# A change to a kernel

A Trainium2 kernel in raw Bass. Each change is traced through the code before it is run; then its result is given, and at the end why.

## The inputs

From the reference program:

~~~python
kernel_name = 'mk_flamingo_gated_d1_seqx_r4_c88f54'
~~~

The reference program's inputs, by name, type and shape:

~~~text
x: float32 [32, 112, 256]
ctx_1024: float32 [32, 375, 256]
g_xattn: float32 [1]
g_ffn: float32 [1]
L0_xattn_Wq: float32 [256, 256]
L0_xattn_bq: float32 [256]
L0_xattn_Wk: float32 [256, 256]
L0_xattn_bk: float32 [256]
L0_xattn_Wv: float32 [256, 256]
L0_xattn_bv: float32 [256]
L0_xattn_Wo: float32 [256, 256]
L0_xattn_bo: float32 [256]
L0_xattn_w1: float32 [64, 3]
L0_xattn_b1: float32 [64]
L0_xattn_w2: float32 [64, 64]
L0_xattn_b2: float32 [64]
L0_xattn_w3: float32 [1, 64]
L0_xattn_b3: float32 [1]
L0_ffn_w_gate: float32 [1024, 256]
L0_ffn_w_up: float32 [1024, 256]
L0_ffn_w_down: float32 [256, 1024]
~~~

## The kernel

This version passes the check below. Parts that the changes do not touch are left out, as marked.

~~~python
import math
from contextlib import ExitStack
import concourse.bass as bass
from concourse import mybir
F32 = mybir.dt.float32
BF16 = mybir.dt.bfloat16
ALU = mybir.AluOpType
ACT = mybir.ActivationFunctionType
AX = mybir.AxisListType
B, SQ, SK, D = 32, 112, 375, 256
H, DK = 16, 16
P = 128
C = D // P
HG = P // DK
KC = 3
KR = SK // KC
VW = 32
F = 1024
FC = F // P
DH = 64
LOG_T_MIN, LOG_T_MAX = math.log(0.1), math.log(10.0)
EPS = 1e-5
ROUND = 1.5 * 2.0 ** 23
FLT_MAX = 3.4028234663852886e38
PARTS = 3
K_STACK = [0, 1, 2, 0, 1, 0]
STACK = len(K_STACK) * DK
MROW = STACK
SLOTS = 8
RING = 4
BACK = 20
LOOP_FROM = 6
TURNS = (B - 2 - LOOP_FROM) // RING
def attention(nc, cst, x_d, ctx_d, qbounce, res, st2):
    es = ExitStack()
    with es:
        def sb(name, shape, dt=F32):
            return es.enter_context(nc.sbuf_tensor(name, shape, dt))
        def ps(name, shape, dt=F32):
            return es.enter_context(nc.psum_tensor(name, shape, dt))
        def sem(name):
            return es.enter_context(nc.semaphore(name))
# ... lines 43 to 49 left out
        ident, identb = sb("ident_sb", [P, P]), sb("identb_sb", [P, P], BF16)
        hmask = sb("hmask_sb", [P, HG])
        tgbo = sb("tgbo", [P, D])
        st1, mv = sb("st1", [SQ, B, 6]), sb("mv", [SQ, B, 2])
        rstd, vpe, sdev = sb("rstd", [SQ, B]), sb("vpe", [SQ, B]), sb("sdev", [SQ, B])
        ctxt = sb("ctxt", [P, RING, C, SK])
        xn, xnt = sb("xn", [SQ, D]), sb("xnt", [P, C, SQ])
# ... lines 57 to 63 left out
        nmp, nmr, nmt = sb("nmp", [SQ, PARTS, H], BF16), sb("nmr", [SQ, H]), sb("nmt", [PARTS * H, SQ], BF16)
# ... lines 65 to 73 left out
        rl, on, onn, ong = sb("rl", [SQ, H]), sb("on", [SQ, D]), sb("onn", [SQ, D]), sb("ong", [SQ, D])
# ... lines 75 to 77 left out
        RIDE, RIDE_M = KC * SQ, (KC + 1) * SQ
        p_o = ps("p_o", [P, H // 4, SQ])
        p_m = ps("p_m", [P, 512])
        s_gate = sem("s_gate")
        s_w, s_x, s_k = sem("s_weights"), sem("s_x_loaded"), sem("s_consts")
        s_ctx = [sem(f"s_ctx{i}") for i in range(RING)]
        s_pre = sem("s_setup_dve")
        s_prp, s_pra = sem("s_setup_pool"), sem("s_setup_act")
        s_xn, s_xt, s_xtc = sem("s_xn"), sem("s_xt"), sem("s_xt_copied")
# ... lines 87 to 95 left out
        s_h1, s_g1, s_h2, s_g2, s_h3, s_lt, s_ltx, s_c = (sem(f"s_mlp_{i}") for i in ("h1", "g1", "h2", "g2", "h3", "logt", "clip", "c"))
# ... lines 97 to 99 left out
        WEIGHTS = 15
        TGBO = 3
        def count(per_batch, n_s, j, extra=0):
            return per_batch * n_s + extra + (RING * per_batch) * j
        def ring_count(per_use, n_s, j, ring=RING):
            return per_use * (n_s // ring + 1) + (RING // ring * per_use) * j
        def pair_count(n_s, j):
            return n_s // 2 + 2 * j
        def held(engine, value):
            return value if isinstance(value, int) else engine.snap(value)
        ORDER = [(0, "K0"), (1, "K1"), (2, "OP"), (3, "H2"), (3, "Q"), (4, "V0"), (5, "V1"), (6, "OB")]
        RIDERS = {0: ["OT"], 1: ["XT", "MT"], 2: ["H1"], 3: ["H3"]}
        def active(piece, n):
            if piece in ("V0", "V1"):
                return 0 <= n < B
            if piece in ("XT", "K0", "K1", "Q"):
                return 0 <= n + 1 < B
            if piece == "MT":
                return 0 <= n - 1 < B
            if piece in ("H1", "H2", "H3"):
                return n % 2 == 0 and 2 <= n <= B
            if piece in ("OT", "OP"):
                return 0 <= n - 4 < B
            return 0 <= n - 3 < B
# ... lines 124 to 135 left out
        def before(piece, n, j):
            names = [q for _, q in ORDER]
            at = names.index(piece)
            while n >= -1:
                at -= 1
                if at < 0:
                    n, at = n - 1, len(names) - 1
                if n >= -1 and active(names[at], n):
                    return emptied(names[at], n, j)
            return None
        def timeline(engine, slot):
            for t in range(-SLOTS, SLOTS * LOOP_FROM):
                slot(t, 0)
            with engine.Fori(0, TURNS) as j:
                for u in range(SLOTS * RING):
                    slot(SLOTS * LOOP_FROM + u, j)
            for t in range(SLOTS * (LOOP_FROM + RING * TURNS), SLOTS * (B + 4)):
                slot(t, 0)
        block = es.enter_context(nc.Block())
        @block.sync
        def _(sp):
            sp.dma_start(res[:, :, :], x_d.rearrange("b s d -> s b d")).then_inc(s_x, 16)
            for i in range(2):
                sp.dma_start(ctxt[:, i], ctx_d[i].rearrange("(c p) k -> p c k", p=P)).then_inc(s_ctx[i], 16)
            for dst, name in ((wq, "wqt"), (wk, "wkt"), (wv, "wvt"), (wo, "wot")):
                sp.dma_start(dst[:, :, :], cst[name].rearrange("(c p) o -> p c o", p=P)).then_inc(s_w, 16)
            for dst, name in ((bq, "bq"), (bk, "bk"), (bv, "bv"), (bo, "bo"), (w2t, "w2t"), (w3b, "w3b"),
                              (b1, "b1"), (b2, "b2"), (b3, "b3"), (gx, "gx")):
                sp.dma_start(dst[:, :], cst[name]).then_inc(s_w, 16)
            sp.dma_start(w1b[:, :, :], cst["w1b"]).then_inc(s_w, 16)
            sp.dma_start(ident[:, :], cst["ident"]).then_inc(s_k, 16)
            sp.dma_start(hmask[:, :], cst["hmask"]).then_inc(s_k, 16)
            def slot(t, j):
                n, p = divmod(t, SLOTS)
                f = n + 1
                if p == 0 and n >= 0 and n + 2 < B:
                    src = ctx_d[held(sp, n + 2 + RING * j)]
                    if n >= 2:
                        sp.wait_ge(s_vmm, count(2, n - 2, j, 2))
                    sp.dma_start(ctxt[:, (n + 2) % RING], src.rearrange("(c p) k -> p c k", p=P)).then_inc(s_ctx[(n + 2) % RING], 16)
                if p == 1 and 0 <= n - 1 < B:
                    b = n - 1
                    sp.wait_ge(s_mtc, count(1, b, j, 1))
                    sp.dma_start(qst[b % RING][MROW:MROW + PARTS], nmt[:, :]).then_inc(s_mrow, 16)
                if p == 4 and f < B:
                    if f >= RING:
                        sp.wait_ge(s_st, count(2 * SLOTS, f - RING, j, 2 * SLOTS))
                        sp.sem_inc(s_gate, 1)
                    sp.wait_ge(s_kp2, count(2, f, j, 2))
                    for i, part in enumerate(K_STACK):
                        for c in range(C):
                            dst = kst[f % RING][i * DK:(i + 1) * DK].rearrange("d (h c) k -> d h c k", c=C)[:, :, c, :]
                            sp.dma_start(dst, kp[:, f % 2, c, part, :]).then_inc(s_kst[f % RING], 16)
                    sp.wait_ge(s_qp2, count(1, f, j, 1))
                    sp.dma_start(qbounce[f % RING].rearrange("r (p c) q -> p r (c q)", c=C),
                                 qp[:, f % 2].rearrange("p r c q -> p r (c q)")).then_inc(s_qd, 16)
                    sp.wait_ge(s_qd, count(16, f, j, 16))
                    for row, first in ((0, 0), (3, 1), (5, 2)):
                        src = qbounce[f % RING][first:PARTS].rearrange("r (d h) q -> (r d) (h q)", d=DK)
                        dst = qst[f % RING][row * DK:(row + PARTS - first) * DK].rearrange("p h q -> p (h q)")
                        sp.dma_start(dst, src).then_inc(s_qst[f % RING], 16)
            timeline(sp, slot)
        @block.gpsimd
        def _(pool):
            for i in range(RING):
                nc.gpsimd.memset(va[i][:, :, :, DK:VW], 1.0).then_inc(s_prp, 1)
                pool.wait_ge(s_prp, 2 * i + 1)
                nc.gpsimd.memset(kst[i][MROW:MROW + PARTS, :, :], 1.0).then_inc(s_prp, 1)
                pool.wait_ge(s_prp, 2 * i + 2)
            def slot(t, j):
                n, p = divmod(t, SLOTS)
                f, m = n + 1, n - 3
                if p == 0 and 0 <= n - 1 < B:
                    b = n - 1
                    src = nm[:, b % RING, :]
                    pool.wait_ge(s_max, count(SLOTS, b, j, SLOTS))
                    if b > 0:
                        pool.wait_ge(s_mt, count(1, b, j))
                    pool.sem_inc(s_gate, 1)
                    nc.gpsimd.tensor_scalar(nmp[:, 0], src, 1.0, 0.0, ALU.mult, ALU.add).then_inc(s_mpx, 1)
                    pool.wait_ge(s_mpx, count(3, b, j, 1))
                    nc.gpsimd.tensor_tensor(nmr[:, :], src, nmp[:, 0], ALU.subtract).then_inc(s_mpx, 1)
                    pool.wait_ge(s_mpx, count(3, b, j, 2))
                    pool.sem_inc(s_gate, 1)
                    nc.gpsimd.tensor_scalar(nmp[:, 1], nmr[:, :], 1.0, 0.0, ALU.mult, ALU.add).then_inc(s_mpx, 1)
                    pool.wait_ge(s_mpx, count(3, b, j, 3))
                    nc.gpsimd.tensor_tensor(nmp[:, 2], nmr[:, :], nmp[:, 1], ALU.subtract).then_inc(s_mp, 1)
                if p in (0, 1) and f < B:
                    c = p
                    pool.wait_ge(s_kr1, count(2, f, j, c + 1))
                    pool.sem_inc(s_gate, 1)
                    nc.gpsimd.tensor_scalar(kp[:, f % 2, c, 1], r1k[:, c], 1.0, 0.0, ALU.mult, ALU.add).then_inc(s_kp1, 1)
                    pool.wait_ge(s_kp1, count(2, f, j, c + 1))
                    nc.gpsimd.tensor_tensor(kp[:, f % 2, c, 2], r1k[:, c], kp[:, f % 2, c, 1], ALU.subtract).then_inc(s_kp2, 1)
                if p == 3 and f < B:
                    pool.wait_ge(s_qr1, count(2, f, j, 2))
                    pool.sem_inc(s_gate, 1)
                    nc.gpsimd.tensor_scalar(qp[:, f % 2, 1], r1q[:, :, :], 1.0, 0.0, ALU.mult, ALU.add).then_inc(s_qp1, 1)
                    pool.wait_ge(s_qp1, count(1, f, j, 1))
                    nc.gpsimd.tensor_tensor(qp[:, f % 2, 0], r1q[:, :, :], qp[:, f % 2, 1], ALU.subtract).then_inc(s_qp2, 1)
                if p == 6 and 0 <= m < B:
                    if m == 0:
                        pool.wait_ge(s_x, 16)
                        pool.wait_ge(s_pre, TGBO)
                    if m > 0:
                        pool.wait_ge(s_x2, count(1, m, j))
                    nc.gpsimd.tensor_tensor(xb[:, :], res[:, m + RING * j, :], tgbo[0:SQ, :], ALU.add).then_inc(s_xb, 1)
                    pool.wait_ge(s_on, count(1, m, j, 1))
                    pool.sem_inc(s_gate, 1)
                    nc.gpsimd.tensor_scalar(onn[:, :], on[:, :], 0.0, -FLT_MAX, ALU.min, ALU.max).then_inc(s_onx, 1)
                    nc.gpsimd.tensor_scalar(on[:, :], on[:, :], FLT_MAX, 0.0, ALU.min, ALU.max).then_inc(s_onx, 1)
                    if m > 0:
                        pool.wait_ge(s_ott, count(1, m, j))
                    pool.wait_ge(s_onx, count(2, m, j, 2))
                    nc.gpsimd.tensor_tensor(ong[:, :], onn[:, :], on[:, :], ALU.add).then_inc(s_ong, 1)
            timeline(pool, slot)
# ... lines 252 to 254 left out
            def chain(ins):
                steps[0] += 1
                ins.then_inc(s_pre, 1)
                dve.wait_ge(s_pre, steps[0])
# ... lines 259 to 315 left out
                    def upto(i):
                        dve.wait_ge(s_fx, 7 * (n // 2 - 1) + i + (7 * 2) * j)
# ... lines 318 to 375 left out
        def _(act):
# ... lines 377 to 380 left out
            def slot(t, j):
# ... lines 382 to 397 left out
                if p == 2 and f < B:
# ... lines 399 to 401 left out
                    for c in range(C):
                        last = nc.scalar.copy(xnt[:, c, :], p_t[c][:, RIDE:RIDE + SQ])
                    last.then_inc(s_xtc, 1)
                if p == 3 and pair:
                    act.wait_ge(s_h2, pair_count(n, j))
                    if n > 2:
                        act.wait_ge(s_h3, pair_count(n, j) - 1)
                    nc.scalar.activation(hid2[:, :], p_m[0:DH, 0:2 * H], ACT.Gelu, bias=b2[:, 0:1]).then_inc(s_g2, 1)
                if 0 <= t - 1 < SLOTS * B:
                    ne, pe_ = divmod(t - 1, SLOTS)
# ... lines 412 to 420 left out
                if 0 <= r < SLOTS * B:
# ... lines 422 to 424 left out
                    for i in range(2):
                        h = 2 * pr + i
                        act.wait_ge(s_st, count(2 * SLOTS, nr, j, h + 1))
                        if h == 0 and nr % 2 == 0:
                            act.wait_ge(s_c, nr // 2 + 1 + 2 * j)
                        nc.scalar.activation(pt[:, (2 * r + i) % 8], p_t[i][0:KR, 0:RIDE].rearrange("k (c q) -> k c q", c=KC), ACT.Exp,
                                             scale=ct[0:KR, nr % RING, h:h + 1]).then_inc(s_e2, 1)
                if p == 2 and pair:
                    act.wait_ge(s_h1, pair_count(n, j))
                    if n > 2:
                        act.wait_ge(s_h2, pair_count(n, j) - 1)
                    nc.scalar.activation(hid1[:, :], p_t[0][0:DH, RIDE:RIDE + 2 * H], ACT.Gelu, bias=b1[:, 0:1]).then_inc(s_g1, 1)
                if p == 3 and pair:
                    act.wait_ge(s_h3, pair_count(n, j))
                    nc.scalar.activation(lt[:, :], p_t[0][:, RIDE:RIDE + 2 * H], ACT.Identity, bias=b3[:, 0:1]).then_inc(s_lt, 1)
                if p == 4 and pair:
                    act.wait_ge(s_ltx, 3 * (n // 2) + 6 * j)
                    r0 = (n - 2) % RING
                    nc.scalar.activation(ct[:, r0:r0 + 2].rearrange("p b h -> p (b h)"), lt2[:, :], ACT.Exp, scale=-1.0).then_inc(s_c, 1)
                if p in (0, 1) and f < B:
                    c = p
# ... lines 446 to 457 left out
                if p == 5 and 0 <= m < B:
                    act.wait_ge(s_pv, count(4, m, j, 4))
                    if m > 0:
                        act.wait_ge(s_ob, count(1, m, j))
                    nc.scalar.copy(oa[:, :, :], p_o[:, :, :]).then_inc(s_oc, 1)
            timeline(act, slot)
        @block.tensor
        def _(pe):
            pe.wait_ge(s_pre, 11)
            def take(piece, n, j):
                free = before(piece, n, j)
                if free is not None:
                    pe.wait_ge(*free)
            def slot(t, j):
                n, p = divmod(t, SLOTS)
                f, m, m4 = n + 1, n - 3, n - 4
                mm = nc.tensor.matmul
                if p == 3 and active("H2", n):
                    take("H2", n, j)
                    pe.wait_ge(s_g1, pair_count(n, j))
                    pe.sem_inc(s_gate, 1)
                    mm(p_m[0:DH, 0:2 * H], w2t[:, :], hid1[:, :], start=True, stop=True).then_inc(s_h2, 1)
                if 0 <= t < SLOTS * B:
                    if p == 0:
# ... lines 482 to 503 left out
                if p == 3 and f < B:
                    take("Q", n, j)
                    pe.wait_ge(s_xtc, count(1, f, j, 1))
                    for c in range(C):
                        for k in range(C):
# ... lines 509 to 527 left out
                if 0 <= r < SLOTS * B:
                    nr, pr = divmod(r, SLOTS)
                    if pr == 0:
                        pe.wait_ge(s_mrow, count(16, nr, j, 16))
                        if nr == 0:
                            pe.wait_ge(s_prp, 2 * RING)
                    for i in range(2):
                        h = 2 * pr + i
# ... lines 536 to 547 left out
                if p == 1 and active("XT", n):
                    pe.wait_ge(s_xn, count(1, f, j, 1))
                    for c in range(C):
                        last = nc.tensor.transpose(p_t[c][:, RIDE:RIDE + SQ], xn[:, c * P:(c + 1) * P], ident[0:SQ, 0:SQ])
                    last.then_inc(s_xt, 1)
                if p == 1 and active("MT", n):
                    pe.wait_ge(s_mp, count(1, n - 1, j, 1))
                    pe.sem_inc(s_gate, 1)
                    nc.tensor.transpose(p_t[0].ap().bitcast(BF16)[0:PARTS * H, 2 * RIDE_M:2 * RIDE_M + SQ], nmp[:, :, :].rearrange("q r h -> q (r h)"),
                                        identb[0:SQ, 0:SQ]).then_inc(s_mt, 1)
                if p == 2 and active("H1", n):
                    pe.wait_ge(s_feat, pair_count(n, j))
# ... lines 560 to 562 left out
                    mm(hp, w1b[0:SQ, 1], nm[:, r0:r0 + 2].rearrange("q b h -> q (b h)"), start=False, stop=False)
                    mm(hp, w1b[0:SQ, 2], fd[:, :], start=False, stop=True).then_inc(s_h1, 1)
                if p == 3 and active("H3", n):
                    pe.wait_ge(s_g2, pair_count(n, j))
                    mm(p_t[0][:, RIDE:RIDE + 2 * H], w3b[:, :], hid2[:, :], start=True, stop=True).then_inc(s_h3, 1)
                g = r - 2
                if 0 <= g < SLOTS * B and g % 2 == 1:
# ... lines 570 to 582 left out
def ffn(nc, cst, res, st2, out_d):
    es = ExitStack()
    with es:
        def sb(name, shape, dt=F32):
            return es.enter_context(nc.sbuf_tensor(name, shape, dt))
        def ps(name, shape, dt=F32):
            return es.enter_context(nc.psum_tensor(name, shape, dt))
        def sem(name):
            return es.enter_context(nc.semaphore(name))
        WC = D * F // P
        wraw = [sb(f"wraw{i}", [P, WC]) for i in range(3)]
        wq8 = [sb(f"wq8_{i}", [P, WC], BF16) for i in range(3)]
        wsum, wtot = sb("wsum", [P, 3]), sb("wtot", [P, 3])
        wscale = sb("wscale", [P, 3])
        ones, identb, ident = sb("ones", [P, P]), sb("identb2", [P, P], BF16), sb("ident2", [P, P])
        gf, tgf, tgd = sb("gf_sb", [P, 1]), sb("tgf", [P, 1]), sb("tgd", [P, 1])
        mv, rstd, vpe, sdev = sb("mv2", [SQ, B, 2]), sb("rstd2", [SQ, B]), sb("vpe2", [SQ, B]), sb("sdev2", [SQ, B])
        xn = [sb(f"fxn{i}", [SQ, D]) for i in range(2)]
        xr = [sb(f"fxr{i}", [SQ, D]) for i in range(2)]
        xq = [sb(f"fxq{i}", [SQ, D], BF16) for i in range(2)]
        xqt = [sb(f"fxqt{i}", [P, C, SQ], BF16) for i in range(2)]
        sc = [sb(f"fsc{i}", [SQ, 12]) for i in range(2)]
        sg = [sb(f"fsg{i}", [SQ, F]) for i in range(2)]
        hh = [sb(f"fh{i}", [SQ, F]) for i in range(2)]
        hr = [sb(f"fhr{i}", [SQ, F]) for i in range(2)]
        hq = [sb(f"fhq{i}", [SQ, F], BF16) for i in range(2)]
        hqt = [sb(f"fhqt{i}", [P, FC, SQ], BF16) for i in range(2)]
        yo = [sb(f"fyo{i}", [SQ, D]) for i in range(2)]
        p_g, p_u = ps("p_g", [P, F]), ps("p_u", [P, F])
        p_xt = ps("p_xt", [P, C, SQ], BF16)
        p_ht = ps("p_ht", [P, FC, SQ], BF16)
        p_y = [ps(f"p_y{i}", [P, 512]) for i in range(2)]
        s_w, s_pre, s_pra, s_prp, s_tot = (sem(f"s_f_{i}") for i in ("weights", "setup_dve", "setup_act", "setup_pool", "wtotals"))
        s_xn, s_sx, s_xr, s_xc, s_xq, s_xt, s_xtc = (sem(f"s_f_{i}") for i in ("xn", "xscale", "xround", "xclip", "xquant", "xt", "xt_copied"))
        s_gu, s_sg, s_h, s_sh, s_hr, s_hc, s_hq = (sem(f"s_f_{i}") for i in ("gateup", "silu", "h", "hscale", "hround", "hclip", "hquant"))
        s_ht, s_htc, s_y, s_yo = (sem(f"s_f_{i}") for i in ("ht", "ht_copied", "down", "y"))
        s_out = [sem("s_f_out0"), sem("s_f_out1")]
        s_gate = sem("s_f_gate")
        block = es.enter_context(nc.Block())
        @block.sync
        def _(sp):
            sp.dma_start(wraw[0][:, :], cst["wgt"].rearrange("(c p) o -> p c o", p=P)).then_inc(s_w, 16)
            sp.dma_start(wraw[1][:, :], cst["wut"].rearrange("(c p) o -> p c o", p=P)).then_inc(s_w, 16)
            sp.dma_start(wraw[2][:, :], cst["wdt"].rearrange("(c p) o -> p c o", p=P)).then_inc(s_w, 16)
            sp.dma_start(ident[:, :], cst["ident"]).then_inc(s_w, 16)
            sp.dma_start(gf[:, :], cst["gf"]).then_inc(s_w, 16)
            with sp.Fori(0, B // 2) as j:
                for i in range(2):
                    sp.wait_ge(s_yo, 2 * j + (i + 1))
                    sp.dma_start(out_d[2 * j + i], yo[i][:, :]).then_inc(s_out[i], 16)
            for i in range(2):
                sp.wait_ge(s_out[i], 16 * (B // 2))
        @block.gpsimd
        def _(pool):
            nc.gpsimd.memset(ones[:, :], 1.0).then_inc(s_prp, 1)
            pool.wait_ge(s_pre, 4)
            for i in range(3):
                nc.gpsimd.tensor_scalar(wraw[i][:, :], wraw[i][:, :], wscale[:, i:i + 1], ROUND, ALU.mult, ALU.add).then_inc(s_prp, 1)
            for i in range(3):
                pool.wait_ge(s_prp, 2 + i)
                nc.gpsimd.tensor_scalar(wraw[i][:, :], wraw[i][:, :], -ROUND, 1.0, ALU.add, ALU.mult).then_inc(s_prp, 1)
            for i in range(3):
                pool.wait_ge(s_prp, 5 + i)
                nc.gpsimd.tensor_scalar(wq8[i][:, :], wraw[i][:, :], 1.0, -1.0, ALU.min, ALU.max).then_inc(s_prp, 1)
            with pool.Fori(0, B // 2) as j:
                for i in range(2):
                    n = 2 * j + i
                    pool.wait_ge(s_xr, n + 1)
                    pool.sem_inc(s_gate, 1)
                    nc.gpsimd.tensor_scalar(xr[i][:, :], xr[i][:, :], ROUND + 127.0, ROUND - 128.0, ALU.min, ALU.max).then_inc(s_xc, 1)
                    pool.wait_ge(s_hr, n + 1)
                    pool.sem_inc(s_gate, 1)
                    nc.gpsimd.tensor_scalar(hr[i][:, :], hr[i][:, :], ROUND + 127.0, ROUND - 128.0, ALU.min, ALU.max).then_inc(s_hc, 1)
        @block.vector
        def _(dve):
            steps = [0]
            def chain(ins):
                steps[0] += 1
                ins.then_inc(s_pre, 1)
                dve.wait_ge(s_pre, steps[0])
            dve.wait_ge(s_w, 80)
            for i in range(3):
                last = nc.vector.tensor_reduce(wsum[:, i:i + 1], wraw[i][:, :], axis=AX.X, op=ALU.add, apply_absolute_value=True)
            chain(last)
            nc.vector.tensor_copy(identb[:, :], ident[:, :])
            dve.wait_ge(s_tot, 1)
            chain(nc.vector.tensor_scalar(wtot[:, :], p_y[0][:, 0:3], 1.0 / (D * F), None, ALU.mult))
            chain(nc.vector.tensor_scalar(wtot[:, :], wtot[:, :], 1e-5, None, ALU.max))
            chain(nc.vector.reciprocal(wscale[:, :], wtot[:, :]))
            dve.wait_ge(s_pra, 1)
            chain(nc.vector.tensor_tensor(tgd[:, :], tgf[:, :], wtot[:, 2:3], ALU.mult))
            for b in range(B):
                last = nc.vector.bn_aggr(mv[:, b], st2[:, b])
            chain(last)
            chain(nc.vector.tensor_scalar(vpe[:, :], mv[:, :, 1], EPS, None, ALU.add))
            dve.wait_ge(s_pra, 2)
            chain(nc.vector.reciprocal(rstd[:, :], sdev[:, :]))
            with dve.Fori(0, B // 2) as j:
                for i in range(2):
                    n = 2 * j + i
                    s = sc[i]
                    nc.vector.tensor_scalar(xn[i][:, :], res[:, n, :], mv[:, n, 0:1], rstd[:, bass.ds(n, 1)], ALU.subtract, ALU.mult).then_inc(s_xn, 1)
                    dve.wait_ge(s_xn, 4 * n + 1)
                    nc.vector.tensor_reduce(s[:, 0:1], xn[i][:, :], axis=AX.X, op=ALU.max, apply_absolute_value=True).then_inc(s_xn, 1)
                    dve.wait_ge(s_xn, 4 * n + 2)
                    nc.vector.tensor_scalar(s[:, 1:2], s[:, 0:1], 1e-5, 1.0 / 127.0, ALU.max, ALU.mult).then_inc(s_xn, 1)
                    dve.wait_ge(s_xn, 4 * n + 3)
                    nc.vector.reciprocal(s[:, 2:3], s[:, 1:2]).then_inc(s_xn, 1)
                    nc.vector.tensor_scalar(s[:, 4:6], wtot[0:SQ, 0:2], s[:, 1:2], None, ALU.mult).then_inc(s_sx, 1)
                    dve.wait_ge(s_xc, n + 1)
                    nc.vector.tensor_scalar(xq[i][:, :], xr[i][:, :], -ROUND, None, ALU.add).then_inc(s_xq, 1)
                    dve.wait_ge(s_xt, n + 1)
                    nc.vector.tensor_copy(xqt[i][:, :, :], p_xt[:, :, :]).then_inc(s_xtc, 1)
                    dve.wait_ge(s_sg, n + 1)
                    nc.vector.scalar_tensor_tensor(out=hh[i][:, :], in0=p_u[0:SQ, :], scalar=s[:, 5:6], in1=sg[i][:, :],
                                                   op0=ALU.mult, op1=ALU.mult).then_inc(s_h, 1)
                    dve.wait_ge(s_h, 3 * n + 1)
                    nc.vector.tensor_reduce(s[:, 6:7], hh[i][:, :], axis=AX.X, op=ALU.max, apply_absolute_value=True).then_inc(s_h, 1)
                    dve.wait_ge(s_h, 3 * n + 2)
                    nc.vector.tensor_scalar(s[:, 7:8], s[:, 6:7], 1e-5, 1.0 / 127.0, ALU.max, ALU.mult).then_inc(s_h, 1)
                    dve.wait_ge(s_h, 3 * n + 3)
                    nc.vector.reciprocal(s[:, 8:9], s[:, 7:8]).then_inc(s_sh, 1)
                    nc.vector.tensor_scalar(s[:, 9:10], tgd[0:SQ, :], s[:, 7:8], None, ALU.mult)
                    dve.wait_ge(s_hc, n + 1)
                    nc.vector.tensor_scalar(hq[i][:, :], hr[i][:, :], -ROUND, None, ALU.add).then_inc(s_hq, 1)
                    dve.wait_ge(s_ht, n + 1)
                    nc.vector.tensor_copy(hqt[i][:, :, :], p_ht[:, :, :]).then_inc(s_htc, 1)
                    dve.wait_ge(s_y, n + 1)
                    dve.wait_ge(s_out[i], 16 * j)
                    nc.vector.scalar_tensor_tensor(out=yo[i][:, :], in0=p_y[i][0:SQ, 0:D], scalar=s[:, 9:10], in1=res[:, n, :],
                                                   op0=ALU.mult, op1=ALU.add).then_inc(s_yo, 1)
        @block.scalar
        def _(act):
            act.wait_ge(s_w, 80)
            nc.scalar.activation(tgf[:, :], gf[:, :], ACT.Tanh).then_inc(s_pra, 1)
            act.wait_ge(s_pre, 7)
            nc.scalar.activation(sdev[:, :], vpe[:, :], ACT.Sqrt).then_inc(s_pra, 1)
            with act.Fori(0, B // 2) as j:
                for i in range(2):
                    n = 2 * j + i
                    act.wait_ge(s_xn, 4 * n + 4)
                    nc.scalar.activation(xr[i][:, :], xn[i][:, :], ACT.Copy, scale=sc[i][:, 2:3], bias=ROUND).then_inc(s_xr, 1)
                    act.wait_ge(s_gu, n + 1)
                    act.wait_ge(s_sx, n + 1)
                    nc.scalar.activation(sg[i][:, :], p_g[0:SQ, :], ACT.Silu, scale=sc[i][:, 4:5]).then_inc(s_sg, 1)
                    act.wait_ge(s_sh, n + 1)
                    nc.scalar.activation(hr[i][:, :], hh[i][:, :], ACT.Copy, scale=sc[i][:, 8:9], bias=ROUND).then_inc(s_hr, 1)
        @block.tensor
        def _(pe):
            pe.wait_ge(s_pre, 1)
            pe.wait_ge(s_prp, 1)
            nc.tensor.matmul(p_y[0][:, 0:3], ones[:, :], wsum[:, :], start=True, stop=True).then_inc(s_tot, 1)
            pe.wait_ge(s_prp, 10)
            pe.wait_ge(s_pre, 2)
            with pe.Fori(0, B // 2) as j:
                for i in range(2):
                    n = 2 * j + i
                    pe.wait_ge(s_xq, n + 1)
                    for c in range(C):
                        last = nc.tensor.transpose(p_xt[:, c, :], xq[i][:, c * P:(c + 1) * P], identb[0:SQ, 0:SQ])
                    last.then_inc(s_xt, 1)
                    pe.wait_ge(s_xtc, n + 1)
                    for w, dst in ((0, p_g), (1, p_u)):
                        for hf in range(2):
                            for k in range(C):
                                last = nc.tensor.matmul(dst[0:SQ, hf * 512:(hf + 1) * 512], xqt[i][:, k, :],
                                                        wq8[w][:, k * F + hf * 512:k * F + (hf + 1) * 512], start=(k == 0), stop=(k == C - 1))
                    last.then_inc(s_gu, 1)
                    pe.wait_ge(s_hq, n + 1)
                    for c in range(FC):
                        last = nc.tensor.transpose(p_ht[:, c, :], hq[i][:, c * P:(c + 1) * P], identb[0:SQ, 0:SQ])
                    last.then_inc(s_ht, 1)
                    pe.wait_ge(s_htc, n + 1)
                    for k in range(FC):
                        last = nc.tensor.matmul(p_y[i][0:SQ, 0:D], hqt[i][:, k, :], wq8[2][:, k * D:(k + 1) * D], start=(k == 0), stop=(k == FC - 1))
                    last.then_inc(s_y, 1)
def gated_block(nc, x_d, ctx_d, cst, out_d):
    qbounce = nc.dram_tensor("qbounce", (RING, PARTS, DK * H, SQ), BF16).ap()
    with nc.sbuf_tensor("res", [SQ, B, D], F32) as res, nc.sbuf_tensor("st2", [SQ, B, 6], F32) as st2:
        attention(nc, cst, x_d, ctx_d, qbounce, res, st2)
        ffn(nc, cst, res, st2, out_d)
def kernel(x, ctx_1024, g_xattn, g_ffn, L0_xattn_Wq, L0_xattn_bq, L0_xattn_Wk, L0_xattn_bk, L0_xattn_Wv, L0_xattn_bv,
# ... lines 765 to 769 left out
    def rows(a, n=P):
        a = np.asarray(a).reshape(-1)
        return np.broadcast_to(a, (n, a.size))
    def by_tile(w):
        w = np.asarray(w)
        return w.reshape(HG, C, DK, -1).transpose(1, 2, 0, 3).reshape(D, -1)
    arrays = {
# ... lines 777 to 786 left out
        "ident": np.eye(P, dtype=np.float32), "hmask": np.tile(np.eye(HG, dtype=np.float32), (DK, 1)),
# ... lines 788 to 790 left out
    aps = {k[:-5]: nc.dram_tensor(k, a.shape, mybir.dt.from_np(a.dtype), kind="ExternalInput").ap() for k, a in arrays.items()}
    out = nc.dram_tensor("out_dram", (B, SQ, D), F32, kind="ExternalOutput").ap()
# ... lines 793 to 795 left out
~~~

## The check

Each version is built for the chip and then run in the instruction-level simulator with its race detector on. The run must end, and the outputs must be finite and agree with the reference within bounds. A version can fail by a data race, a semaphore race, a deadlock, NaN or inf, wrong values, a read of memory that it has not written, or a refusal by the build. The simulator fills memory that was never written with NaN and refuses most reads of bytes that still belong to an earlier tile.

## Change 1, to the kernel above

~~~diff
--- before.py
+++ after.py
@@ -590,6 +590,7 @@
         def sem(name):
             return es.enter_context(nc.semaphore(name))
         WC = D * F // P
+        HF = F // 2
         wraw = [sb(f"wraw{i}", [P, WC]) for i in range(3)]
         wq8 = [sb(f"wq8_{i}", [P, WC], BF16) for i in range(3)]
         wsum, wtot = sb("wsum", [P, 3]), sb("wtot", [P, 3])
@@ -597,165 +598,245 @@
         ones, identb, ident = sb("ones", [P, P]), sb("identb2", [P, P], BF16), sb("ident2", [P, P])
         gf, tgf, tgd = sb("gf_sb", [P, 1]), sb("tgf", [P, 1]), sb("tgd", [P, 1])
         mv, rstd, vpe, sdev = sb("mv2", [SQ, B, 2]), sb("rstd2", [SQ, B]), sb("vpe2", [SQ, B]), sb("sdev2", [SQ, B])
+        nmr = sb("nmr2", [SQ, B])
+        xmax, xsc, xinv, gus = sb("xmax", [SQ, B]), sb("xsc", [SQ, B]), sb("xinv", [SQ, B]), sb("gus", [SQ, B, 2])
+        hmax, hsc, hinv, ysc = sb("hmax", [SQ, B]), sb("hsc", [SQ, B]), sb("hinv", [SQ, B]), sb("ysc", [SQ, B])
         xn = [sb(f"fxn{i}", [SQ, D]) for i in range(2)]
         xr = [sb(f"fxr{i}", [SQ, D]) for i in range(2)]
         xq = [sb(f"fxq{i}", [SQ, D], BF16) for i in range(2)]
         xqt = [sb(f"fxqt{i}", [P, C, SQ], BF16) for i in range(2)]
-        sc = [sb(f"fsc{i}", [SQ, 12]) for i in range(2)]
         sg = [sb(f"fsg{i}", [SQ, F]) for i in range(2)]
         hh = [sb(f"fh{i}", [SQ, F]) for i in range(2)]
         hr = [sb(f"fhr{i}", [SQ, F]) for i in range(2)]
         hq = [sb(f"fhq{i}", [SQ, F], BF16) for i in range(2)]
         hqt = [sb(f"fhqt{i}", [P, FC, SQ], BF16) for i in range(2)]
         yo = [sb(f"fyo{i}", [SQ, D]) for i in range(2)]
-        p_g, p_u = ps("p_g", [P, F]), ps("p_u", [P, F])
+        p_g, p_u = ([ps(f"p_{n}{i}", [P, HF]) for i in range(2)] for n in "gu")
         p_xt = ps("p_xt", [P, C, SQ], BF16)
         p_ht = ps("p_ht", [P, FC, SQ], BF16)
         p_y = [ps(f"p_y{i}", [P, 512]) for i in range(2)]
         s_w, s_pre, s_pra, s_prp, s_tot = (sem(f"s_f_{i}") for i in ("weights", "setup_dve", "setup_act", "setup_pool", "wtotals"))
-        s_xn, s_sx, s_xr, s_xc, s_xq, s_xt, s_xtc = (sem(f"s_f_{i}") for i in ("xn", "xscale", "xround", "xclip", "xquant", "xt", "xt_copied"))
-        s_gu, s_sg, s_h, s_sh, s_hr, s_hc, s_hq = (sem(f"s_f_{i}") for i in ("gateup", "silu", "h", "hscale", "hround", "hclip", "hquant"))
+        s_xn, s_xmx, s_xsc, s_xinv, s_xr, s_xq, s_xt, s_xtc = (sem(f"s_f_{i}") for i in (
+            "xn", "xmax", "xscale", "xinverse", "xround", "xquant", "xt", "xt_copied"))
+        s_g, s_u, s_sg, s_h, s_hmx, s_hsc, s_hinv, s_hr, s_hq = (sem(f"s_f_{i}") for i in (
+            "gated", "up", "silu", "h", "hmax", "hscale", "hinverse", "hround", "hquant"))
         s_ht, s_htc, s_y, s_yo = (sem(f"s_f_{i}") for i in ("ht", "ht_copied", "down", "y"))
         s_out = [sem("s_f_out0"), sem("s_f_out1")]
-        s_gate = sem("s_f_gate")
+        XN, XMAX, XROUND, XT, GU, SILU, MUL, HROUND, HT, HTC, DOWN, OUT = 5, 4, 3, 2, 1, 1, 0, -1, -2, -2, -2, -3
+        FIRST, LAST = -XN, B - OUT
+        FROM = 3
+        TURNS2 = (B - XN - FROM) // 2
+        def timeline(engine, slot):
+            for s in range(FIRST, FROM):
+                slot(s, 0)
+            with engine.Fori(0, TURNS2) as j:
+                for u in range(2):
+                    slot(FROM + u, 2 * j)
+            for s in range(FROM + 2 * TURNS2, LAST):
+                slot(s, 0)
         block = es.enter_context(nc.Block())
         @block.sync
         def _(sp):
-            sp.dma_start(wraw[0][:, :], cst["wgt"].rearrange("(c p) o -> p c o", p=P)).then_inc(s_w, 16)
-            sp.dma_start(wraw[1][:, :], cst["wut"].rearrange("(c p) o -> p c o", p=P)).then_inc(s_w, 16)
-            sp.dma_start(wraw[2][:, :], cst["wdt"].rearrange("(c p) o -> p c o", p=P)).then_inc(s_w, 16)
+            for i, name in enumerate(("wgt", "wut", "wdt")):
+                sp.dma_start(wraw[i][:, :], cst[name].rearrange("(c p) o -> p c o", p=P)).then_inc(s_w, 16)
             sp.dma_start(ident[:, :], cst["ident"]).then_inc(s_w, 16)
             sp.dma_start(gf[:, :], cst["gf"]).then_inc(s_w, 16)
-            with sp.Fori(0, B // 2) as j:
-                for i in range(2):
-                    sp.wait_ge(s_yo, 2 * j + (i + 1))
-                    sp.dma_start(out_d[2 * j + i], yo[i][:, :]).then_inc(s_out[i], 16)
+            def slot(s, o):
+                n = s + OUT
+                if 0 <= n < B:
+                    out = out_d[n + o]
+                    sp.wait_ge(s_yo, n + 1 + o)
+                    sp.dma_start(out, yo[n % 2][:, :]).then_inc(s_out[n % 2], 16)
+            timeline(sp, slot)
             for i in range(2):
                 sp.wait_ge(s_out[i], 16 * (B // 2))
         @block.gpsimd
         def _(pool):
             nc.gpsimd.memset(ones[:, :], 1.0).then_inc(s_prp, 1)
-            pool.wait_ge(s_pre, 4)
-            for i in range(3):
-                nc.gpsimd.tensor_scalar(wraw[i][:, :], wraw[i][:, :], wscale[:, i:i + 1], ROUND, ALU.mult, ALU.add).then_inc(s_prp, 1)
-            for i in range(3):
-                pool.wait_ge(s_prp, 2 + i)
-                nc.gpsimd.tensor_scalar(wraw[i][:, :], wraw[i][:, :], -ROUND, 1.0, ALU.add, ALU.mult).then_inc(s_prp, 1)
-            for i in range(3):
-                pool.wait_ge(s_prp, 5 + i)
-                nc.gpsimd.tensor_scalar(wq8[i][:, :], wraw[i][:, :], 1.0, -1.0, ALU.min, ALU.max).then_inc(s_prp, 1)
-            with pool.Fori(0, B // 2) as j:
-                for i in range(2):
-                    n = 2 * j + i
-                    pool.wait_ge(s_xr, n + 1)
-                    pool.sem_inc(s_gate, 1)
-                    nc.gpsimd.tensor_scalar(xr[i][:, :], xr[i][:, :], ROUND + 127.0, ROUND - 128.0, ALU.min, ALU.max).then_inc(s_xc, 1)
-                    pool.wait_ge(s_hr, n + 1)
-                    pool.sem_inc(s_gate, 1)
-                    nc.gpsimd.tensor_scalar(hr[i][:, :], hr[i][:, :], ROUND + 127.0, ROUND - 128.0, ALU.min, ALU.max).then_inc(s_hc, 1)
         @block.vector
         def _(dve):
-            steps = [0]
-            def chain(ins):
-                steps[0] += 1
+            def chain(ins, value):
                 ins.then_inc(s_pre, 1)
-                dve.wait_ge(s_pre, steps[0])
-            dve.wait_ge(s_w, 80)
-            for i in range(3):
-                last = nc.vector.tensor_reduce(wsum[:, i:i + 1], wraw[i][:, :], axis=AX.X, op=ALU.add, apply_absolute_value=True)
-            chain(last)
-            nc.vector.tensor_copy(identb[:, :], ident[:, :])
-            dve.wait_ge(s_tot, 1)
-            chain(nc.vector.tensor_scalar(wtot[:, :], p_y[0][:, 0:3], 1.0 / (D * F), None, ALU.mult))
-            chain(nc.vector.tensor_scalar(wtot[:, :], wtot[:, :], 1e-5, None, ALU.max))
-            chain(nc.vector.reciprocal(wscale[:, :], wtot[:, :]))
-            dve.wait_ge(s_pra, 1)
-            chain(nc.vector.tensor_tensor(tgd[:, :], tgf[:, :], wtot[:, 2:3], ALU.mult))
+                dve.wait_ge(s_pre, value)
             for b in range(B):
                 last = nc.vector.bn_aggr(mv[:, b], st2[:, b])
-            chain(last)
-            chain(nc.vector.tensor_scalar(vpe[:, :], mv[:, :, 1], EPS, None, ALU.add))
+            chain(last, 1)
+            chain(nc.vector.tensor_scalar(vpe[:, :], mv[:, :, 1], EPS, None, ALU.add), 2)
+            dve.wait_ge(s_pra, 1)
+            chain(nc.vector.reciprocal(rstd[:, :], sdev[:, :]), 3)
+            chain(nc.vector.scalar_tensor_tensor(out=nmr[:, :], in0=mv[:, :, 0], scalar=-1.0, in1=rstd[:, :], op0=ALU.mult, op1=ALU.mult), 4)
+            for i in range(3):
+                dve.wait_ge(s_w, 16 * (i + 1))
+                last = nc.vector.tensor_reduce(wsum[:, i:i + 1], wraw[i][:, :], axis=AX.X, op=ALU.add, apply_absolute_value=True)
+            chain(last, 5)
+            dve.wait_ge(s_tot, 1)
+            chain(nc.vector.tensor_scalar(wtot[:, :], p_y[0][:, 0:3], 1.0 / (D * F), None, ALU.mult), 6)
+            chain(nc.vector.tensor_scalar(wtot[:, :], wtot[:, :], 1e-5, None, ALU.max), 7)
+            chain(nc.vector.reciprocal(wscale[:, :], wtot[:, :]), 8)
+            dve.wait_ge(s_w, 80)
+            nc.vector.tensor_copy(identb[:, :], ident[:, :])
             dve.wait_ge(s_pra, 2)
-            chain(nc.vector.reciprocal(rstd[:, :], sdev[:, :]))
-            with dve.Fori(0, B // 2) as j:
-                for i in range(2):
-                    n = 2 * j + i
-                    s = sc[i]
-                    nc.vector.tensor_scalar(xn[i][:, :], res[:, n, :], mv[:, n, 0:1], rstd[:, bass.ds(n, 1)], ALU.subtract, ALU.mult).then_inc(s_xn, 1)
-                    dve.wait_ge(s_xn, 4 * n + 1)
-                    nc.vector.tensor_reduce(s[:, 0:1], xn[i][:, :], axis=AX.X, op=ALU.max, apply_absolute_value=True).then_inc(s_xn, 1)
-                    dve.wait_ge(s_xn, 4 * n + 2)
-                    nc.vector.tensor_scalar(s[:, 1:2], s[:, 0:1], 1e-5, 1.0 / 127.0, ALU.max, ALU.mult).then_inc(s_xn, 1)
-                    dve.wait_ge(s_xn, 4 * n + 3)
-                    nc.vector.reciprocal(s[:, 2:3], s[:, 1:2]).then_inc(s_xn, 1)
-                    nc.vector.tensor_scalar(s[:, 4:6], wtot[0:SQ, 0:2], s[:, 1:2], None, ALU.mult).then_inc(s_sx, 1)
-                    dve.wait_ge(s_xc, n + 1)
-                    nc.vector.tensor_scalar(xq[i][:, :], xr[i][:, :], -ROUND, None, ALU.add).then_inc(s_xq, 1)
-                    dve.wait_ge(s_xt, n + 1)
-                    nc.vector.tensor_copy(xqt[i][:, :, :], p_xt[:, :, :]).then_inc(s_xtc, 1)
-                    dve.wait_ge(s_sg, n + 1)
-                    nc.vector.scalar_tensor_tensor(out=hh[i][:, :], in0=p_u[0:SQ, :], scalar=s[:, 5:6], in1=sg[i][:, :],
-                                                   op0=ALU.mult, op1=ALU.mult).then_inc(s_h, 1)
-                    dve.wait_ge(s_h, 3 * n + 1)
-                    nc.vector.tensor_reduce(s[:, 6:7], hh[i][:, :], axis=AX.X, op=ALU.max, apply_absolute_value=True).then_inc(s_h, 1)
-                    dve.wait_ge(s_h, 3 * n + 2)
-                    nc.vector.tensor_scalar(s[:, 7:8], s[:, 6:7], 1e-5, 1.0 / 127.0, ALU.max, ALU.mult).then_inc(s_h, 1)
-                    dve.wait_ge(s_h, 3 * n + 3)
-                    nc.vector.reciprocal(s[:, 8:9], s[:, 7:8]).then_inc(s_sh, 1)
-                    nc.vector.tensor_scalar(s[:, 9:10], tgd[0:SQ, :], s[:, 7:8], None, ALU.mult)
-                    dve.wait_ge(s_hc, n + 1)
-                    nc.vector.tensor_scalar(hq[i][:, :], hr[i][:, :], -ROUND, None, ALU.add).then_inc(s_hq, 1)
-                    dve.wait_ge(s_ht, n + 1)
-                    nc.vector.tensor_copy(hqt[i][:, :, :], p_ht[:, :, :]).then_inc(s_htc, 1)
-                    dve.wait_ge(s_y, n + 1)
-                    dve.wait_ge(s_out[i], 16 * j)
-                    nc.vector.scalar_tensor_tensor(out=yo[i][:, :], in0=p_y[i][0:SQ, 0:D], scalar=s[:, 9:10], in1=res[:, n, :],
-                                                   op0=ALU.mult, op1=ALU.add).then_inc(s_yo, 1)
+            chain(nc.vector.tensor_tensor(tgd[:, :], tgf[:, :], wtot[:, 2:3], ALU.mult), 9)
+            for i in range(3):
+                dve.wait_ge(s_pra, 3 + i)
+                chain(nc.vector.tensor_scalar(wq8[i][:, :], wraw[i][:, :], -ROUND, 1.0, ALU.add, ALU.min), 10 + 2 * i)
+                chain(nc.vector.tensor_scalar(wq8[i][:, :], wq8[i][:, :], -1.0, None, ALU.max), 11 + 2 * i)
+            def slot(s, o):
+                n = s + MUL
+                if 0 <= n < B:
+                    for hf in range(2):
+                        dve.wait_ge(s_sg, 2 * n + hf + 1 + 2 * o)
+                        dve.wait_ge(s_u, 2 * n + hf + 1 + 2 * o)
+                        if hf == 0 and n >= 2:
+                            dve.wait_ge(s_hr, n - 1 + o)
+                        nc.vector.scalar_tensor_tensor(out=hh[n % 2][:, hf * HF:(hf + 1) * HF], in0=p_u[hf][0:SQ, :], scalar=gus[:, n + o, 1:2],
+                                                       in1=sg[n % 2][:, hf * HF:(hf + 1) * HF], op0=ALU.mult, op1=ALU.mult).then_inc(s_h, 1)
+                n = s + XMAX
+                if 0 <= n < B:
+                    dve.wait_ge(s_xn, n + 1 + o)
+                    nc.vector.tensor_reduce(xmax[:, bass.ds(n + o, 1)], xn[n % 2][:, :], axis=AX.X, op=ALU.max, apply_absolute_value=True).then_inc(s_xmx, 1)
+                n = s + MUL
+                if 0 <= n < B:
+                    dve.wait_ge(s_h, 2 * n + 2 + 2 * o)
+                    nc.vector.tensor_reduce(hmax[:, bass.ds(n + o, 1)], hh[n % 2][:, :], axis=AX.X, op=ALU.max, apply_absolute_value=True).then_inc(s_hmx, 1)
+                n = s + XMAX
+                if 0 <= n < B:
+                    dve.wait_ge(s_xmx, n + 1 + o)
+                    nc.vector.tensor_scalar(xsc[:, bass.ds(n + o, 1)], xmax[:, bass.ds(n + o, 1)], 1e-5, 1.0 / 127.0, ALU.max, ALU.mult).then_inc(s_xsc, 1)
+                n = s + MUL
+                if 0 <= n < B:
+                    dve.wait_ge(s_hmx, n + 1 + o)
+                    nc.vector.tensor_scalar(hsc[:, bass.ds(n + o, 1)], hmax[:, bass.ds(n + o, 1)], 1e-5, 1.0 / 127.0, ALU.max, ALU.mult).then_inc(s_hsc, 1)
+                n = s + XMAX
+                if 0 <= n < B:
+                    dve.wait_ge(s_xsc, n + 1 + o)
+                    nc.vector.tensor_scalar(gus[:, n + o, :], wtot[0:SQ, 0:2], xsc[:, bass.ds(n + o, 1)], None, ALU.mult)
+                    nc.vector.reciprocal(xinv[:, bass.ds(n + o, 1)], xsc[:, bass.ds(n + o, 1)]).then_inc(s_xinv, 1)
+                n = s + MUL
+                if 0 <= n < B:
+                    dve.wait_ge(s_hsc, n + 1 + o)
+                    nc.vector.tensor_tensor(ysc[:, bass.ds(n + o, 1)], tgd[0:SQ, :], hsc[:, bass.ds(n + o, 1)], ALU.mult)
+                    nc.vector.reciprocal(hinv[:, bass.ds(n + o, 1)], hsc[:, bass.ds(n + o, 1)]).then_inc(s_hinv, 1)
+                n = s + HROUND
+                if 0 <= n < B:
+                    dve.wait_ge(s_hr, n + 1 + o)
+                    if n >= 2:
+                        dve.wait_ge(s_ht, n - 1 + o)
+                    nc.vector.tensor_scalar(hq[n % 2][:, :], hr[n % 2][:, :], -ROUND, 127.0, ALU.add, ALU.min).then_inc(s_hq, 1)
+                n = s + XROUND
+                if 0 <= n < B:
+                    dve.wait_ge(s_xr, n + 1 + o)
+                    if n >= 2:
+                        dve.wait_ge(s_xt, n - 1 + o)
+                    nc.vector.tensor_scalar(xq[n % 2][:, :], xr[n % 2][:, :], -ROUND, 127.0, ALU.add, ALU.min).then_inc(s_xq, 1)
+                n = s + OUT
+                if 0 <= n < B:
+                    dve.wait_ge(s_y, n + 1 + o)
+                    if n >= 2:
+                        dve.wait_ge(s_out[n % 2], 16 * (n // 2) + 8 * o)
+                    nc.vector.scalar_tensor_tensor(out=yo[n % 2][:, :], in0=p_y[n % 2][0:SQ, 0:D], scalar=ysc[:, bass.ds(n + o, 1)],
+                                                   in1=res[:, n + o, :], op0=ALU.mult, op1=ALU.add).then_inc(s_yo, 1)
+            timeline(dve, slot)
         @block.scalar
         def _(act):
+            act.wait_ge(s_pre, 2)
+            nc.scalar.activation(sdev[:, :], vpe[:, :], ACT.Sqrt).then_inc(s_pra, 1)
             act.wait_ge(s_w, 80)
             nc.scalar.activation(tgf[:, :], gf[:, :], ACT.Tanh).then_inc(s_pra, 1)
-            act.wait_ge(s_pre, 7)
-            nc.scalar.activation(sdev[:, :], vpe[:, :], ACT.Sqrt).then_inc(s_pra, 1)
-            with act.Fori(0, B // 2) as j:
-                for i in range(2):
-                    n = 2 * j + i
-                    act.wait_ge(s_xn, 4 * n + 4)
-                    nc.scalar.activation(xr[i][:, :], xn[i][:, :], ACT.Copy, scale=sc[i][:, 2:3], bias=ROUND).then_inc(s_xr, 1)
-                    act.wait_ge(s_gu, n + 1)
-                    act.wait_ge(s_sx, n + 1)
-                    nc.scalar.activation(sg[i][:, :], p_g[0:SQ, :], ACT.Silu, scale=sc[i][:, 4:5]).then_inc(s_sg, 1)
-                    act.wait_ge(s_sh, n + 1)
-                    nc.scalar.activation(hr[i][:, :], hh[i][:, :], ACT.Copy, scale=sc[i][:, 8:9], bias=ROUND).then_inc(s_hr, 1)
+            act.wait_ge(s_pre, 8)
+            for i in range(3):
+                nc.scalar.activation(wraw[i][:, :], wraw[i][:, :], ACT.Copy, scale=wscale[:, i:i + 1], bias=ROUND).then_inc(s_pra, 1)
+            def slot(s, o):
+                n = s + XROUND
+                if 0 <= n < B:
+                    act.wait_ge(s_xinv, n + 1 + o)
+                    if n >= 2:
+                        act.wait_ge(s_xq, n - 1 + o)
+                    nc.scalar.activation(xr[n % 2][:, :], xn[n % 2][:, :], ACT.Copy, scale=xinv[:, bass.ds(n + o, 1)], bias=ROUND).then_inc(s_xr, 1)
+                n = s + XN
+                if 0 <= n < B:
+                    if n >= 2:
+                        act.wait_ge(s_xr, n - 1 + o)
+                    nc.scalar.activation(xn[n % 2][:, :], res[:, n + o, :], ACT.Identity, scale=rstd[:, bass.ds(n + o, 1)],
+                                         bias=nmr[:, bass.ds(n + o, 1)]).then_inc(s_xn, 1)
+                n = s + HROUND
+                if 0 <= n < B:
+                    act.wait_ge(s_hinv, n + 1 + o)
+                    if n >= 2:
+                        act.wait_ge(s_hq, n - 1 + o)
+                    nc.scalar.activation(hr[n % 2][:, :], hh[n % 2][:, :], ACT.Copy, scale=hinv[:, bass.ds(n + o, 1)], bias=ROUND).then_inc(s_hr, 1)
+                n = s + HTC
+                if 0 <= n < B:
+                    act.wait_ge(s_ht, n + 1 + o)
+                    if n >= 2:
+                        act.wait_ge(s_y, n - 1 + o)
+                    nc.scalar.copy(hqt[n % 2][:, :, :], p_ht[:, :, :]).then_inc(s_htc, 1)
+                n = s + XT
+                if 0 <= n < B:
+                    act.wait_ge(s_xt, n + 1 + o)
+                    if n >= 2:
+                        act.wait_ge(s_u, 2 * n - 2 + 2 * o)
+                    nc.scalar.copy(xqt[n % 2][:, :, :], p_xt[:, :, :]).then_inc(s_xtc, 1)
+                n = s + SILU
+                if 0 <= n < B:
+                    for hf in range(2):
+                        act.wait_ge(s_g, 2 * n + hf + 1 + 2 * o)
+                        if n >= 2 and hf == 0:
+                            act.wait_ge(s_h, 2 * n - 2 + 2 * o)
+                        nc.scalar.activation(sg[n % 2][:, hf * HF:(hf + 1) * HF], p_g[hf][0:SQ, :], ACT.Silu, scale=gus[:, n + o, 0:1]).then_inc(s_sg, 1)
+            timeline(act, slot)
         @block.tensor
         def _(pe):
-            pe.wait_ge(s_pre, 1)
+            pe.wait_ge(s_pre, 5)
             pe.wait_ge(s_prp, 1)
             nc.tensor.matmul(p_y[0][:, 0:3], ones[:, :], wsum[:, :], start=True, stop=True).then_inc(s_tot, 1)
-            pe.wait_ge(s_prp, 10)
-            pe.wait_ge(s_pre, 2)
-            with pe.Fori(0, B // 2) as j:
-                for i in range(2):
-                    n = 2 * j + i
-                    pe.wait_ge(s_xq, n + 1)
+            pe.wait_ge(s_pre, 9)
+            def product(dst, wm, lhs, hf):
+                for k in range(C):
+                    last = nc.tensor.matmul(dst[0:SQ, :], lhs[:, k, :], wq8[wm][:, k * F + hf * HF:k * F + (hf + 1) * HF],
+                                            start=(k == 0), stop=(k == C - 1))
+                return last
+            def slot(s, o):
+                n = s + HT
+                if 0 <= n < B:
+                    pe.wait_ge(s_hq, n + 1 + o)
+                    if n > 0:
+                        pe.wait_ge(s_htc, n + o)
+                    for c in range(FC):
+                        last = nc.tensor.transpose(p_ht[:, c, :], hq[n % 2][:, c * P:(c + 1) * P], identb[0:SQ, 0:SQ])
+                    last.then_inc(s_ht, 1)
+                n = s + XT
+                if 0 <= n < B:
+                    pe.wait_ge(s_xq, n + 1 + o)
+                    if n > 0:
+                        pe.wait_ge(s_xtc, n + o)
                     for c in range(C):
-                        last = nc.tensor.transpose(p_xt[:, c, :], xq[i][:, c * P:(c + 1) * P], identb[0:SQ, 0:SQ])
+                        last = nc.tensor.transpose(p_xt[:, c, :], xq[n % 2][:, c * P:(c + 1) * P], identb[0:SQ, 0:SQ])
                     last.then_inc(s_xt, 1)
-                    pe.wait_ge(s_xtc, n + 1)
-                    for w, dst in ((0, p_g), (1, p_u)):
-                        for hf in range(2):
-                            for k in range(C):
-                                last = nc.tensor.matmul(dst[0:SQ, hf * 512:(hf + 1) * 512], xqt[i][:, k, :],
-                                                        wq8[w][:, k * F + hf * 512:k * F + (hf + 1) * 512], start=(k == 0), stop=(k == C - 1))
-                    last.then_inc(s_gu, 1)
-                    pe.wait_ge(s_hq, n + 1)
-                    for c in range(FC):
-                        last = nc.tensor.transpose(p_ht[:, c, :], hq[i][:, c * P:(c + 1) * P], identb[0:SQ, 0:SQ])
-                    last.then_inc(s_ht, 1)
-                    pe.wait_ge(s_htc, n + 1)
+                n = s + GU
+                if 0 <= n < B:
+                    pe.wait_ge(s_xtc, n + 1 + o)
+                    if n == 0:
+                        pe.wait_ge(s_pre, 13)
+                    for hf in range(2):
+                        if n > 0:
+                            pe.wait_ge(s_sg, 2 * n + hf - 1 + 2 * o)
+                        product(p_g[hf], 0, xqt[n % 2], hf).then_inc(s_g, 1)
+                    for hf in range(2):
+                        if n > 0:
+                            pe.wait_ge(s_h, 2 * n + hf - 1 + 2 * o)
+                        product(p_u[hf], 1, xqt[n % 2], hf).then_inc(s_u, 1)
+                n = s + DOWN
+                if 0 <= n < B:
+                    pe.wait_ge(s_htc, n + 1 + o)
+                    if n == 0:
+                        pe.wait_ge(s_pre, 15)
+                    if n >= 2:
+                        pe.wait_ge(s_yo, n - 1 + o)
                     for k in range(FC):
-                        last = nc.tensor.matmul(p_y[i][0:SQ, 0:D], hqt[i][:, k, :], wq8[2][:, k * D:(k + 1) * D], start=(k == 0), stop=(k == FC - 1))
+                        last = nc.tensor.matmul(p_y[n % 2][0:SQ, 0:D], hqt[n % 2][:, k, :], wq8[2][:, k * D:(k + 1) * D], start=(k == 0), stop=(k == FC - 1))
                     last.then_inc(s_y, 1)
+            timeline(pe, slot)
 def gated_block(nc, x_d, ctx_d, cst, out_d):
     qbounce = nc.dram_tensor("qbounce", (RING, PARTS, DK * H, SQ), BF16).ap()
     with nc.sbuf_tensor("res", [SQ, B, D], F32) as res, nc.sbuf_tensor("st2", [SQ, B, 6], F32) as st2:
~~~

### Trace

1. Hunks, in order.
   - `HF = F // 2` = 512.
   - Scalar buffers: `sc` goes; `nmr`, `xmax`, `xsc`, `xinv`, `gus`, `hmax`, `hsc`, `hinv`, `ysc` come, with one column per batch (`gus` has two).
   - `p_g`, `p_u` become two [P, 512] tiles each.
   - Semaphores are renamed and split; `s_gate`, `s_xc`, `s_hc` go.
   - Stage offsets and `timeline` are new: a prologue, a `Fori` of `TURNS2`, and an epilogue.
   - SP stores `yo[n % 2]` by slot.
   - Pool keeps only a memset; weight rounding moves to ACT and DVE.
   - DVE, ACT and PE bodies become skewed slots with `if n >= 2` guards around the reuse waits.

2. Space. SBUF growth is 11 × 32 × 4 = 1408 bytes less the two small `sc` tiles (96 bytes), which is small. PSUM: each `p_g[i]`, `p_u[i]` is 512 × 4 = 2048 bytes, one bank. These four banks replace the earlier two 4096-byte tiles, so the total is unchanged. Each matmul writes 512 fp32 columns, one bank, as the Trainium skill's PSUM page requires.

3. Timeline numbers. `FIRST` = -5, `LAST` = 32 + 3 = 35, `FROM` = 3, `TURNS2` = (32 - 5 - 3)//2 = 12. The prologue is s = -5..2. The loop covers s = 3, 4 with o = 0, 2, ..., 22, hence effective slots 3..26. The epilogue is 27..34. Every batch is covered once. For `OUT`, the loop handles n = 0, 1 plus o, hence batches 0..23; the epilogue handles 24..31. Parity is kept because o is even.

4. Setup. Chain values: 1 `mv`, 2 `vpe`, 3 `rstd`, 4 `nmr`, 5 `wsum`, 6–8 `wtot`/`wscale`, 9 `tgd`, 10–15 `wq8`. ACT gives `s_pra` 1 for `sdev`, 2 for `tgf`, 3–5 for the rounded weights; DVE waits on 1, 2 and 3 + i. PE waits 5 and `s_prp` 1 for the total, 9 for `identb` (issued before step 9), 13 for gate and up weights, 15 for down. DVE waits on `s_tot` before reading `p_y[0]`, and the first `DOWN` write to it comes after 15. No cycle and no unwritten read here. The ACT XN read of `rstd` and `nmr` comes after `act.wait_ge(s_pre, 8)`.

5. Numerics. Could the dropped lower clip of -128 matter? Values are scaled by 127/max|x|, so the rounded value lies within ±127. The upper clip stays in `-ROUND, 127.0, ALU.add, ALU.min`. Weights keep both clips, in two chained steps. The normalisation becomes `rstd*x - mean*rstd`, the same value. Closed.

6. Could the skew deadlock? At slot s:
   - PE `HT` needs `s_hq` of s-2, from DVE slot s-1. `XT` needs `s_xq` of s+2, DVE slot s-1. `GU` needs `s_xtc` of s+1, ACT slot s-1, `s_sg` of batch s, ACT slot s-1, and `s_h` of batch s, the first thing in DVE slot s.
   - DVE MUL at s needs `s_sg` and `s_u` of s, ACT and PE slot s-1. HROUND and XROUND need ACT slot s, whose parts need DVE slot s-1. `OUT` needs `s_y` of s-3, PE slot s-1.
   - ACT HTC and XT need PE slot s transposes; SILU needs PE slot s gate products, which need only slot s-1 of ACT.
   - PE `DOWN` needs ACT HTC in slot s, which follows PE's own `HT`.
   No circle closes.

7. Reuse waits with numbers. `p_g[hf]` for n waits `s_sg` ≥ 2n + hf - 1, which is half hf of n-1: right. `p_u` likewise with `s_h`. `xqt` waits `s_u` ≥ 2n - 2, all of n-2. `sg` waits `s_h` ≥ 2n - 2. `xr`, `hr`, `xq`, `hq` use n - 1, which is batch n-2 finished. These formulae are right wherever the wait is emitted.

8. Where are they emitted in the loop? The guards test the Python n, without o. In the loop body the static n values are: XN 8, 9; XMAX 7, 8; XROUND 6, 7; XT 5, 6; GU and SILU 4, 5; MUL 3, 4; HROUND 2, 3; HT, HTC and DOWN 1, 2; OUT 0, 1. So guards `n >= 2` fail for HTC and DOWN at n = 1, and for OUT at both n = 0 and n = 1. A guard that fails at trace time is missing from all 12 trips.

9. HTC, odd batches: does the missing `s_y` wait expose `hqt[1]`? For batch 3, ACT waits `s_ht` ≥ 4. That transpose is in PE slot 5, after `DOWN` of batch 1 in slot 3. The Trainium skill's TensorE page says matmuls start and complete in program order, so batch 1's reads are done. Closed by `act.wait_ge(s_ht, n + 1 + o)`.

10. DOWN, odd batches: `p_y[1]` for batch 3 is written in PE slot 5 without `s_yo` ≥ 2. In the same slot, earlier, `GU` of batch 6 waits `s_h` ≥ 11, incremented by DVE MUL of batch 5 in DVE slot 5, after DVE `OUT` of batch 1 in slot 4. VectorE is a strict FIFO per the Trainium skill, and its next operation is held until the pipe drains, so the read of `p_y[1]` is over. Closed by `pe.wait_ge(s_h, 2 * n + hf - 1 + 2 * o)`.

11. OUT: `dve.wait_ge(s_out[n % 2], 16 * (n // 2) + 8 * o)` stands under `if n >= 2`, and the loop's n is 0 or 1. It is therefore never emitted for batches 2..23. In trip j = 0, DVE writes `yo[0]` for batch 0, and SP waits `s_yo` ≥ 1 and starts the DMA that reads `yo[0]`. In trip j = 1, n = 0, o = 2: DVE waits only `s_y` ≥ 3 and writes `yo[0]` again.

12. Does another path order the store's read before that write? The store's completion shows only in `s_out`. Its users are this omitted wait and SP's final `sp.wait_ge(s_out[i], 16 * (B // 2))`. After its loads SP increments nothing else, and PE and ACT never wait on `s_out`. So `s_y` ≥ 3 carries nothing about the DMA. The Trainium skill's DMA page states that only the full completion increment tells that a transfer is done. The removed code had `dve.wait_ge(s_out[i], 16 * j)` on every trip. The pair (DMA read of `yo[0]` batch 0, DVE write of `yo[0]` batch 2) is unordered, and the same holds for `yo[1]` with batches 1 and 3.

13. The epilogue emits the wait: batch 24 has 16 × 12 = 192, all twelve earlier stores of that parity. That comes only after the loop's writes have been made.

14. Weighing. The setup counts, the skew and the other buffers hold. The `yo` reuse is unordered in every trip from j = 1 on, whatever the timing. Even if the DMA normally finishes in time so that values stay right, a race detector going by ordering reports it. The forecast is a data race on `yo`, met at batch 2's output write.

Verdict before the run: it fails with a data race (chance of passing: 6 in 100).

### Result

The version failed with a semaphore race.

~~~text
SemaphoreRace: DVE (I-6478) waits for semaphore $168 s_f_weights >= 16, which can be met by SP (I-6384) (incremented it to 16) and also by SP (I-6388) (incremented it to 80): on hardware the wait may pass after either.
~~~

## Trying a fix

The message says that DVE's wait I-6478 for `s_f_weights` >= 16 can be met by SP's load I-6384, which took the count to 16, or by SP's load I-6388, which took it to 80. Five loads add 16 each to `s_w`, with nothing ordering their completions, so a partial total names no particular load. The new line `dve.wait_ge(s_w, 16 * (i + 1))` asks for 16, 32 and 48, and all three are ambiguous: `wraw[0]` may be reduced before it lands. A repair has to wait for the full 80 before the first reduction, as ACT does; this adds no semaphore. Steps 8, 11 and 12 show another fault, an omitted `s_out` wait. Starting the loop at slot 5 makes every `n >= 2` guard true there: OUT then has n = 2, 3 and HTC and DOWN have n = 3, 4.

~~~diff
--- before.py
+++ after.py
@@ -625,5 +625,5 @@
         XN, XMAX, XROUND, XT, GU, SILU, MUL, HROUND, HT, HTC, DOWN, OUT = 5, 4, 3, 2, 1, 1, 0, -1, -2, -2, -2, -3
         FIRST, LAST = -XN, B - OUT
-        FROM = 3
+        FROM = 5
         TURNS2 = (B - XN - FROM) // 2
         def timeline(engine, slot):
@@ -666,6 +666,6 @@
             chain(nc.vector.reciprocal(rstd[:, :], sdev[:, :]), 3)
             chain(nc.vector.scalar_tensor_tensor(out=nmr[:, :], in0=mv[:, :, 0], scalar=-1.0, in1=rstd[:, :], op0=ALU.mult, op1=ALU.mult), 4)
+            dve.wait_ge(s_w, 80)
             for i in range(3):
-                dve.wait_ge(s_w, 16 * (i + 1))
                 last = nc.vector.tensor_reduce(wsum[:, i:i + 1], wraw[i][:, :], axis=AX.X, op=ALU.add, apply_absolute_value=True)
             chain(last, 5)
~~~

The count of 80 needs all five loads, so no other increment can meet the wait. With `FROM = 5`, `TURNS2` is 11: the loop covers slots 5 to 26 and the epilogue 27 to 34, with XN ending at batch 31. OUT waits 16 + 8 * o in its even slot, exactly the earlier stores of that parity, and the next store comes only after that wait. The other ring waits add up. The remaining risk is a fault in the new pipeline that the setup race hid. Chance of passing: 86 in 100.

The patched version passed the check.

The run confirms that both edits together pass the check; the patched version was not run on a chip. Neither edit was tested alone, so the `FROM = 5` mend is not proven by itself. The patch cures the race but adds more order than needed: the first reduction also waits for the later weights, `ident` and `gf`, so the staged start is given up. "A repair has to wait for the full 80" is too strong: a semaphore for each weight load would also mend the race and keep the staged start. DVE's later `dve.wait_ge(s_w, 80)` is now redundant. "in its even slot" is wrong: `OUT` has n = 2 in slot 5 and n = 3 in slot 6, and both wait for 16 + 8 * o.

## Why change 1 failed

The rule is that a partial count on a semaphore shared by DMAs in flight names no transfer. It comes from the Trainium skill's DMA page: completion is not FIFO per issuing engine, and one DMA's early engine completions can fill another's count. The chip would be harmed: stale weights could enter `wsum` and hence the scales. Before the change DVE waited on `s_w` only at the full total, ahead of every reduction.

The trace in hindsight. Step 4 went wrong. It walked the DVE chain, `s_pra` and `s_prp`, yet never counted `dve.wait_ge(s_w, 16 * (i + 1))` against its producers, and still closed with "no unwritten read here". The `.then_inc(s_w, 16)` on all five loads and the removed `dve.wait_ge(s_w, 80)` before the reductions would have shown it. Step 12 applied the completion rule to `s_out` but not here. Step 14 repeats the error where it says that the setup counts hold.

Step 2 miscounts the new buffers, without consequence: they have 1 + 3 + 2 + 4 = 10 columns per batch, so the growth is 10 × 32 × 4 = 1280 bytes per partition before the 96 bytes of `sc` are taken off.

Step 10 overstates VectorE: the skill says that an operation which is not held starts earlier, and that the DRAIN is no visibility fence.

The second fault, found by steps 8, 11 and 12, follows from the printed guards but was never run to a report; the setup wait came first. The patched version does not have it, since the loop's `OUT` guard now holds and the wait is emitted.

To carry over. When a change replaces one wait for the total of several DMAs on a shared semaphore by waits for partial counts, check which DMAs can supply each count. While the DMAs are in flight together, a partial count does not identify what has landed; the full total, or a semaphore per DMA, does. A partial count is sound where every increment that it does not count is ordered after the wait or after the increments that it does count.
